# Masked multi-head attention followed by a top-two expert feed-forward layer

A Trainium2 kernel in raw Bass, and a series of changes to it. Each change is traced through the code, then its result is given.

A first loop, `stage_a`, normalises rows, transposes and projects them on the tensor engine, and leaves router logits and query/key norms through ScalarE squares, Pool sums and ScalarE roots. Attention then runs batch by batch: `project` fills a PSUM bank, VectorE's `prepare` scales it and builds split query/key tiles in `dup`, SP transposes these by DMA, and the tensor engine runs `scores` and `weigh` around ScalarE's exponentials and Pool's masks. Halfway through the batches, tokens sent to their two chosen experts pass through feed-forward tiles, and the results are combined with the attention output. Each engine follows its own instruction stream, and the streams are ordered only by counted semaphores such as `proj_done`, `proj_evac`, `dup_done` and `vp_ready`.

## The inputs

The reference program's inputs, by name, type and shape:

~~~text
L0_attn_x: float32 [16, 512, 128]
L0_attn_Wq: float32 [128, 128]
L0_attn_Wk: float32 [128, 128]
L0_attn_Wv: float32 [128, 128]
L0_attn_Wo: float32 [128, 128]
L0_ffn_Wr: float32 [8, 128]
L0_ffn_W1: float32 [8, 512, 128]
L0_ffn_b1: float32 [8, 512]
L0_ffn_W2: float32 [8, 128, 512]
L0_ffn_b2: float32 [8, 128]
~~~

## The kernel

This version passes the check below. Parts that the changes do not touch are left out, as marked.

~~~python
from contextlib import ExitStack
import concourse.bass as bass
from concourse import mybir
P = 128
ALU = mybir.AluOpType
ACT = mybir.ActivationFunctionType
AX = mybir.AxisListType
F32 = mybir.dt.float32
F16 = mybir.dt.float16
I32 = mybir.dt.int32
U16 = mybir.dt.uint16
def build(nc, x, Wq, Wk, Wv, Wo, Wr, W1, b1, W2_, b2, out):
    NB, N, D = x.shape
    E, M, _ = W1.shape
    H, DH = 16, D // 16
    TB = N // P
    T = NB * TB
    QH, NQ = 4, H // 4
    MC = M // P
    HP = P // 2
    TOPK = 2
    FJ = 2
    FT = FJ * P
    FSH = FT.bit_length() - 1
    FFN_TILES = (TOPK * NB * N + E * (FT - 1)) // FT
    SLOTS = FFN_TILES * FT
    HALF = NB // 2
    EARLY = (TOPK * HALF * N - E * (FT - 1) + FT - 1) // FT
    COVER = (TOPK * HALF * N + E * (FT - 1)) // FT
    RETURN0 = COVER + 2
    BACK0 = RETURN0 + 4
    MOVES = TB * TOPK
    MORE = MOVES + 1
    SENT = MOVES + MORE * (HALF - 1)
    LEAD = 4
    SCALE, NORM_EPS, LN_EPS = 8.0, 1e-12, 1e-5
    UP = 64.0
    NQK = 2 * H
    WV0, WEND = E + 2 * D, E + 3 * D
    B1C, W2C, B2C = M, M + MC, 2 * M + MC
    WX = B2C + D
    ST = 4 * TB
    SELECT = 11
    UN, UW = 12, 3 * N
    KEPT = [0, 1, 2, 3, 4, 5, 6, 2, 3, 4, 5, 6]
    TILE_AT = (0, 3, 1, 2)
    CHUNK = E * FT // P
    FULL = {1: [(0, HP, HP, N - HP), (3, 0, N - HP, HP)], 2: [(1, P + HP, P + HP, N - P - HP), (2, 0, 2 * P + HP, P + HP)]}
    MASK_AT = {1: 0, 2: P}
    PIECES = ["p0 p1 0A12", "p2 p3 0B12", "0A13 0B10 0A11", "0B13 0B11 0A10", "0B21 0A22 0B22", "0A23 0B20 0B23",
              "0A21 0A20 1A12", "1B13 1B12 1B10", "1A11 1A10 1A13", "1B11 1A21 1A20", "1B21 1B22 1B20", "1A22 1B23 1A23"]
    WHERE = {piece: (u, j) for u, unit in enumerate(PIECES) for j, piece in enumerate(unit.split())}
    CHUNKS = ["0p", "0A1", "0B1", "0B2", "0A2", "1p", "1A1", "1B1", "1B2", "1A2"]
    CN = len(CHUNKS)
# ... lines 55 to 57 left out
    LAST_USE = [max(c for c in range(CN) if u in units_of(CHUNKS[c])) for u in range(UN)]
    MASKS = []
# ... lines 60 to 62 left out
    MASKED = [sum(len(m) for m in MASKS[:u + 1]) for u in range(UN)]
    MN = MASKED[-1]
    WV_PARTS = [(0, 0, QH), (QH * DH, 2 * QH, QH)]
# ... lines 66 to 68 left out
    def row_group(piece):
        return int(piece[3]) if piece[1] == "A" else int(piece[3]) ^ 2
    VW = 2 * DH + 2
    with ExitStack() as ctx:
        def sb(name, shape, dt=F32):
            return ctx.enter_context(nc.sbuf_tensor(name, shape, dt))
        def sem(name):
            return ctx.enter_context(nc.semaphore(name))
        def sems(names):
            return [sem(n) for n in names.split()]
        def pair(name):
            return [sem(f"{name}{s}") for s in range(2)]
        def dram(name, shape, dt=F32):
            return nc.dram_tensor(name, shape, dt).ap()
# ... lines 83 to 177 left out
        psum = ctx.enter_context(nc.psum_tensor("psum", [P, 8, 512], F32))
# ... lines 179 to 208 left out
        def some(count):
            return not isinstance(count, int) or count > 0
        def counted_by(eng, count):
            return count if isinstance(count, int) else eng.to_reg(count)
        def known(i, value):
            return isinstance(i, int) and i == value
        def at(i, n=1):
            return slice(i, i + n) if isinstance(i, int) else bass.ds(i, n)
        def tile_of(b, i):
            return i if known(b, 0) else TILE_AT[i]
        def batch_rows(t, b):
            return t.rearrange("b (t p) d -> p (b t) d", p=P)[:, at(TB * b, TB), :]
        def batch_cols(b):
            return xn_cols.rearrange("b d n -> d b n")[:, at(b), :].rearrange("d b n -> d (b n)")
        def tile_rows(t, k):
            return t.rearrange("(u p) d -> p u d", p=P)[:, at(FJ * k, FJ), :]
        def stage_a(eng, step):
            for i in range(4):
                step(i, i % 2, i // 2)
            with eng.Fori(2, NB // 4 - 1) as j:
                step(2 * j, 0, j)
                step(2 * j + 1, 1, j)
            for i in range(NB // 2 - 2, NB // 2):
                step(i, i % 2, i // 2)
# ... lines 233 to 257 left out
        def _(sp):
# ... lines 259 to 277 left out
            def step(i, par, j):
                if not known(i, 0):
                    store(i - 1, 1 - par)
                load_weights(i)
                if not (known(i, NB // 2 - 2) or known(i, NB // 2 - 1)):
                    load_x(i + 2, par)
# ... lines 284 to 292 left out
            def load_xt(b):
                if some(TB * b):
                    sp.wait_ge(proj_done, TB * b)
                sp.dma_start(xt[:], batch_cols(b)).then_inc(xt_in, 16)
            sp.wait_ge(cols_out[0][0], 16 * (NB // 4))
# ... lines 298 to 308 left out
            spare = slot_x[TOPK * T * P:SLOTS, :].rearrange("(p r) d -> p (r d)", p=P)
            sp.dma_start(spare, blank.bitcast(U16)[:, 0:2 * D * (SLOTS // P - TOPK * T)]).then_inc(spared, 16)
            for s in range(2):
                for par in range(2):
# ... lines 313 to 318 left out
            def turn_qk(b, i, par):
                t = tile_of(b, i)
                tiles, units = counted_by(sp, TB * b + i + 1), counted_by(sp, UN * (b - 1))
                sp.wait_ge(made, 1)
                sp.wait_ge(dup_done, tiles)
                if some(b - 1):
                    sp.wait_ge(scored, units)
                sp.wait_ge(made, 1)
                to = qks[:, par].rearrange("p s q n -> p (s q) n")[:, :, t * P:(t + 1) * P]
                sp.dma_start_transpose(to, dup[:, t].rearrange("p s h c -> p (s h c)")).then_inc(qk_turned[t], 16)
            for t in range(TB):
                turn_qk(0, t, 0)
            sp.wait_ge(norms_ready, NB)
            load_rows(0, 0)
            load_rows(1, 1)
# ... lines 334 to 355 left out
            def body(b, par, second=False, last=False):
                if not last:
                    for t in range(TB):
                        if not second:
                            rows_due(b, t)
                        if t == TB - 1 and known(b, HALF - 1):
                            first_tiles()
                        turn_qk(b + 1, t, 1 - par)
                    if not (known(b, HALF - 1) or known(b, NB - 2)):
                        load_xt(b + 2)
                if not second:
                    rows_due(b, TB)
                else:
                    if not known(b, HALF):
                        count = counted_by(sp, MOVES * (b - 1))
                        sp.wait_ge(made, 1)
                        sp.wait_ge(combined, count)
                        store_out(b - HALF - 1)
                        store_out(b - 2)
# ... lines 375 to 379 left out
                def step(k, s):
                    if isinstance(k, int) and k + 3 == EARLY:
                        for j in range(2):
                            sp.wait_ge(moved[j], 8 * MOVES * NB)
                    if not isinstance(k, int) or k + 3 < FFN_TILES:
                        load_tile(k + 3, 1 - s)
                    if not known(k, 0):
                        store_tile(k - 1, 1 - s)
                    if known(k, 3):
                        load_xt(HALF + 1)
                    if isinstance(k, int) and k < 4:
                        load_acc(T // 2 + T // 8 * k, T // 8)
                    if isinstance(k, int) and k in (0, 3, 6, 9, 13, 16):
                        m = HALF + 2 + (0, 3, 6, 9, 13, 16).index(k)
                        load_rows(m, m % 2)
# ... lines 395 to 413 left out
        def _(pool):
# ... lines 415 to 424 left out
            pool.memset(weight[:], 1.0)
            pool.memset(ones[:], 1.0).then_inc(made, 1)
            pool.wait_ge(made, 1)
            for m in (identf, identh):
                pool.affine_select(out=m[:], in_=m[:], compare_op=ALU.is_equal, fill=0.0, base=0,
# ... lines 430 to 432 left out
            pool.affine_select(out=barred[:], in_=barred[:], compare_op=ALU.is_ge, fill=-60000.0, base=HP,
                               pattern=[[1, HP]], channel_multiplier=-1).then_inc(made, 1)
            pool.affine_select(out=my_expert[:], in_=my_expert[:], compare_op=ALU.is_ge, fill=0.0, base=0,
                               pattern=[[-P // E, E]], channel_multiplier=1).then_inc(blank_made, 1)
# ... lines 437 to 446 left out
            pool.affine_select(out=my_expert[:], in_=my_expert[:], compare_op=ALU.is_gt, fill=0.0, base=P // E,
                               pattern=[[P // E, E]], channel_multiplier=-1)
            pool.memset(cnt[:], 0.0).then_inc(made, 1)
            pool.memset(blank, 0.0).then_inc(blank_made, 1)
            pool.wait_ge(residue_ready, 2)
# ... lines 452 to 457 left out
            def sum_squares(i, par):
# ... lines 459 to 461 left out
                for s in range(2):
                    b = 2 * i + s
                    src = sq[:, par, s].rearrange("p t (h d) -> p t h d", d=DH)
                    count = counted_by(pool, TB * (b + 1))
                    pool.wait_ge(made, 1)
                    pool.wait_ge(sq_ready, count)
                    if some(b):
                        count = counted_by(pool, b)
                        pool.wait_ge(ss_ready, count)
                    pool.tensor_tensor(half_sums, src[:, :, :, 0:4], src[:, :, :, 4:8], ALU.add).then_inc(halves, 1)
                    pool.wait_ge(halves, 2 * b + 1)
# ... lines 473 to 475 left out
                    if some(b - 1):
                        pool.wait_ge(norms_ready, b - 1)
                    pool.tensor_tensor(sums[:, s], quarter_sums[:, :, :, 0], quarter_sums[:, :, :, 1], ALU.add)\
                        .then_inc(ss_ready, 1)
            def step(i, par, j):
                if not known(i, 0):
                    sum_squares(i - 1, 1 - par)
# ... lines 483 to 499 left out
            def move(m, j, o, back, early=False):
                if o == 0:
# ... lines 502 to 504 left out
                    if back:
                        pool.tensor_copy(idx[:, j], slots[:, at(TB * m, TB), :]).then_inc(idx_ready, 1)
                        count = counted_by(pool, m + 1)
                        pool.wait_ge(made, 1)
                        pool.wait_ge(idx_ready, count)
                        count = counted_by(pool, MOVES * (m - 1))
                        pool.wait_ge(made, 1)
                        if some(count):
                            pool.wait_ge(combined, count)
# ... lines 514 to 522 left out
            def exps_done(count):
                count = counted_by(pool, count)
                pool.wait_ge(made, 1)
                pool.wait_ge(exp_done, count)
            def mask(b, k):
# ... lines 528 to 534 left out
            SENDS = (0, 1, 3, 4, 5, 6, 8, 9, 11)
            BACKS = (0, 1, 3, 4, 6, 7, 9, 10)
# ... lines 537 to 540 left out
            def body(b, par, second=False, last=False):
                if known(b, HALF):
                    for s in range(2):
                        pool.wait_ge(y_out[s], 16 * ((FFN_TILES + 1 - s) // 2))
                for k in range(UN):
                    mask(b, k)
                    if known(b, 0) and k == 1:
                        pad_last_tiles()
                    if known(b, 0) and k == 5:
                        pool.wait_ge(routed, 1)
                        pool.wait_ge(padded, 16)
                    if not second and not known(b, 0):
                        send(b, k)
                        continue
                    order = [[BACKS.index(u)] if u in BACKS else [] for u in range(UN)]
                    if known(b, 0):
                        order = [[], [], [], [], [], [0], [1, 2], [3], [4, 5], [6], [7], []]
                    if last:
                        order = [[0, 1], [2, 3], [4, 5], [6, 7]] + [[]] * (UN - 4)
                    for o in order[k]:
                        move(b, par, o, second)
            def at_tile(k, phase):
                if phase == 0:
                    if some(k - 1):
                        count = counted_by(pool, k - 1)
                        pool.wait_ge(made, 1)
                        pool.wait_ge(y_done, count)
                elif phase == 3:
                    count = counted_by(pool, MC * (k + 1))
                    pool.wait_ge(made, 1)
                    pool.wait_ge(gelu_done, count)
                else:
                    count = counted_by(pool, 2 * k + phase)
                    pool.wait_ge(made, 1)
                    pool.wait_ge(hid_done, count)
            def paced(m, j, k, back):
# ... lines 577 to 603 left out
        def _(act):
            def deviation(i):
                for s in range(2):
                    act.wait_ge(mv_ready, 2 * i + s + 1)
                    act.activation(std[:, s], mv[:, s, :, 1], ACT.Sqrt).then_inc(std_ready, 1)
            def part_rows(i, s):
                act.wait_ge(xn_ready, 2 * i + s + 1)
                if some(16 * i):
                    act.wait_ge(rows_out[s], 16 * i)
                act.copy(split[:, s], whole[:, s]).then_inc(split_done, 1)
            def squares(i, par, s):
                for t in range(TB):
                    tile = TB * (2 * i + s) + t
                    if t == 0 and some(2 * i + s - 3):
                        act.wait_ge(ss_ready, 2 * i + s - 3)
                    act.wait_ge(joint_done, tile + 1)
                    act.activation(sq[:, par, s, t, :], psum[:, 2 + t, E:WV0], ACT.Square)
                    act.copy(logits[:, at(tile), :], psum[:, 2 + t, 0:E].rearrange("p (a e) -> p a e", a=1))\
                        .then_inc(sq_ready, 1)
            def roots(i):
                for s in range(2):
                    act.wait_ge(ss_ready, 2 * i + s + 1)
                    act.activation(norms[:, at(TB * (2 * i + s), TB), :], sums[:, s], ACT.Sqrt, scale=1.0 / UP ** 2)\
                        .then_inc(norms_ready, 1)
            def step(i, par, j):
                for s in range(2):
                    act.wait_ge(tr_done, 2 * i + s + 1)
                    if some(16 * j):
                        act.wait_ge(cols_out[par][s], 16 * j)
                        act.wait_ge(joint_done, TB * (2 * i + s - 3))
                    act.copy(xts[:, par, s], psum[:, s, :]).then_inc(xts_ready, 1)
                part_rows(i, 0)
                if not (known(i, 0) or known(i, 1) or known(i, 2)):
                    roots(i - 3)
                if not known(i, 0):
                    squares(i - 1, 1 - par, 0)
                if not known(i, NB // 2 - 1):
                    deviation(i + 1)
                part_rows(i, 1)
                if not known(i, 0):
                    squares(i - 1, 1 - par, 1)
                for k in range(2):
                    act.wait_ge(wtr_done, 2 * i + k + 1)
                    w = wexp[:, at(i), k * W2C:k * W2C + M]
                    act.copy(w, psum[:, 6 + k, :].rearrange("p (a m) -> p a m", a=1)).then_inc(wt_ready, 1)
            deviation(0)
            stage_a(act, step)
            roots(NB // 2 - 3)
            for s in range(2):
                squares(NB // 2 - 1, 1, s)
            for i in range(NB // 2 - 2, NB // 2):
                roots(i)
            def body(b, par, second=False, last=False):
                for k in range(UN):
                    act.wait_ge(scored, UN * b + k + 1)
                    sharing = [u for u in range(UN) if KEPT[u] == KEPT[k]]
                    if sharing[0] < k:
                        act.wait_ge(weighed, CN * b + LAST_USE[sharing[0]] + 1)
                    elif not known(b, 0):
                        act.wait_ge(weighed, CN * (b - 1) + LAST_USE[sharing[-1]] + 1)
                    act.activation(prob[:, KEPT[k], :], score[k % 2], ACT.Exp, scale=SCALE / UP ** 2)\
                        .then_inc(exp_done, 1)
            def gelus(k, s):
                for c in range(MC):
                    if c % 2 == 0:
                        act.wait_ge(hid_done, 2 * k + c // 2 + 1)
                    if c == 0:
                        if some(k - 1):
                            act.wait_ge(y_done, k - 1)
                    act.activation(hs[:, s, c, :], psum[:, 2 * s + c // 2, (c % 2) * FT:(c % 2 + 1) * FT],
                                   ACT.Gelu, bias=ws[:, s, B1C + c:B1C + c + 1]).then_inc(gelu_done, 1)
            def between():
                act.wait_ge(selected, T // ST)
                act.activation(gapx[:, 0, :], gap[:], ACT.Exp).then_inc(gap_exp, 1)
                expert_tiles(act, gelus)
            attention(act, body, between)
        @block.tensor
        def _(pe):
            pe.wait_ge(made, 2)
            def joint(i, par):
                for s in range(2):
                    pe.wait_ge(xts_ready, 2 * i + s + 1)
                    for t in range(TB):
                        tile = TB * (2 * i + s) + t
                        if some(tile - TB + 1):
                            pe.wait_ge(sq_ready, tile - TB + 1)
                        pe.matmul(psum[:, 2 + t, 0:WV0], xts[:, par, s, t * P:(t + 1) * P], wall[:, 0:WV0],
                                  start=True, stop=True).then_inc(joint_done, 1)
            def step(i, par, j):
                for s in range(2):
                    pe.wait_ge(xn_ready, 2 * i + s + 1)
                    if some(2 * i + s - 1):
                        pe.wait_ge(xts_ready, 2 * i + s - 1)
                    for t in range(TB):
                        mm = pe.transpose(psum[:, s, t * P:(t + 1) * P], xns[:, s, t, :], identf[:])
                    mm.then_inc(tr_done, 1)
                if known(i, 1):
                    pe.wait_ge(w_in, 48)
                if not known(i, 0):
                    joint(i - 1, 1 - par)
                pe.wait_ge(wn_in, 32 * (i + 1))
                if some(2 * i):
                    pe.wait_ge(wt_ready, 2 * i)
                for c in range(MC):
                    mm = pe.transpose(psum[:, 6, c * P:(c + 1) * P], w1n[:, c, :], identf[:])
                mm.then_inc(wtr_done, 1)
                for c in range(MC):
                    mm = pe.transpose(psum[:, 7, c * P:(c + 1) * P], w2n[:, c * P:(c + 1) * P], identf[:])
                mm.then_inc(wtr_done, 1)
            stage_a(pe, step)
            def project(b, i):
                t = tile_of(b, i)
                if i == 0:
                    pe.wait_ge(xt_in, 16 * (b + 1))
                if not known(b, 0):
                    if i == 0 and known(b, 1):
                        pe.wait_ge(ranks_read, 1)
                    if i == 0 and some(b - 2):
                        pe.wait_ge(added, b - 2)
                    pe.wait_ge(proj_evac, TB * b + i)
                bank = psum[:, t, :] if known(b, 0) else psum[:, 7, :]
                pe.matmul(bank[:, 0:3 * D], xt[:, t * P:(t + 1) * P], wall[:, E:WEND], start=True, stop=True)\
                    .then_inc(proj_done, 1)
            pairs = [v[:, i].rearrange("p (m j) x -> p m (j x)", j=2) for i in range(2)]
            def queries(ap, kt, first, cols):
                ap = ap[:, first:first + cols]
                return ap.rearrange("p (a c) -> p a c", c=HP)[:, ::-1, :] if kt == 2 else ap
            def scores(b, par, k):
                n = UN * b + k
                if k == 0:
                    for t in range(TB):
                        pe.wait_ge(qk_turned[t], 16 * (b + 1))
                if some(n - 1):
                    pe.wait_ge(exp_done, n - 1)
                s = score[k % 2]
                names = PIECES[k].split()
                if names[0][0] == "p":
                    bias = barred[:].rearrange("p (a c) -> p a c", a=1).broadcast_to([P, 2 * TB, HP])
# ... lines 742 to 761 left out
            def weigh(b, par, c):
                chunk = CHUNKS[c]
                o = int(chunk[0])
                if c == 0:
                    pe.wait_ge(proj_evac, TB * (b + 1))
                    if known(b, 0):
                        pe.wait_ge(counts_read, 1)
                if c in (0, 5) and some(2 * b + o):
                    pe.wait_ge(o_evac, 2 * b + o)
                if chunk[1] == "p":
                    pe.wait_ge(exp_done, UN * b + 2)
                    pe.wait_ge(vp_ready, b + 1)
                    for kt in range(TB):
                        for g in range(QH):
                            u, j = WHERE[f"p{g}"]
                            col = j * N + (TB * o + kt) * HP
                            mm = pe.matmul(ps_o[32 * g:32 * g + VW, kt * P:kt * P + HP],
                                           vp[:, par, kt * H // 2 + QH * o + g, :], prob[:, KEPT[u], col:col + HP],
                                           start=(kt == 0), stop=False,
                                           skip_group_check=True)
                else:
                    pe.wait_ge(masked, MN * b + MASKED[max(units_of(chunk))])
                    for i in range(2):
                        kt, col, first, cols = FULL[int(chunk[2])][i]
                        for g in range(QH):
                            u, j = WHERE[f"{chunk}{g}"]
                            odd = (DH + 1) * (chunk[1] == "B")
                            mm = pe.matmul(queries(ps_o[32 * g:32 * g + VW], kt, first, cols),
                                           pairs[par][:, kt * H // 2 + QH * o + g, odd:odd + VW],
                                           prob[:, KEPT[u], j * N + col:j * N + col + cols],
                                           start=False, stop=(c in (4, CN - 1) and i == 1),
                                           skip_group_check=True)
                mm.then_inc(weighed, 1)
            def out_project(b, projected):
                pe.wait_ge(ot_ready, b + 1)
                pe.wait_ge(proj_evac, projected)
                for t in range(TB):
                    mm = pe.matmul(ps_out[:, t * D:(t + 1) * D], ot[:, t * P:(t + 1) * P], wo[:],
# ... lines 800 to 810 left out
            pe.wait_ge(wt_ready, 2 * (NB // 2))
            pe.transpose(psum[:, 5, 0:E * MC], b1n[:], identf[0:E * MC, 0:E * MC]).then_inc(btr_done, 1)
            pe.wait_ge(bt_ready, 1)
            pe.wait_ge(proj_evac, TB)
            scores(0, 0, 0)
            pe.wait_ge(selected, T // ST)
            flat_both = both[:].rearrange("p t e -> p (t e)")
            for c in range(T * E // P):
# ... lines 819 to 836 left out
            def first_batch():
                for k in range(3, UN):
# ... lines 839 to 841 left out
                    elif k == 4:
                        project(1, 0)
                    elif k in (5, 6, 7):
                        weigh(0, 0, k - 4)
                    elif k == 8:
                        project(1, 1)
                    elif k == 9:
                        weigh(0, 0, 4)
                        project(1, 2)
                    elif k == 10:
                        weigh(0, 0, 5)
                        weigh(0, 0, 6)
                    else:
                        project(1, 3)
                        weigh(0, 0, 7)
            def body(b, par, second=False, last=False):
                if known(b, HALF):
                    pe.wait_ge(gelu_done, MC * FFN_TILES)
                    pe.wait_ge(ys_ready, FFN_TILES)
                fresh = known(b, 0) or known(b, HALF)
                if known(b, 0):
                    first_batch()
                    return
                for k in range(UN):
                    scores(b, par, k)
                    if k == 1 and not last:
                        project(b + 1, 0)
                    elif k == 2 and not fresh:
                        weigh(b - 1, 1 - par, 8)
                    elif k == 3:
                        if not fresh:
                            weigh(b - 1, 1 - par, 9)
                        if not last:
                            project(b + 1, 1)
                    elif k == 4:
                        weigh(b, par, 0)
                    elif k == 5:
                        if not last:
                            project(b + 1, 2)
                        weigh(b, par, 1)
                    elif k == 6:
                        weigh(b, par, 2)
                    elif k == 7:
                        if not last:
                            project(b + 1, 3)
                        weigh(b, par, 3)
                    elif k == 8 and known(b, 1):
                        pe.wait_ge(pick_ready, 1)
                        pe.wait_ge(proj_evac, TB * (b + 2))
                        pe.matmul(ps_pick, pick[:], identh[:, 0:FFN_TILES], start=True, stop=True).then_inc(picked, 1)
                    elif k == 9:
                        weigh(b, par, 4)
                        if known(b, 1):
                            pe.wait_ge(wo_in, 16 * 4 * QH)
                            pe.wait_ge(plan_ready, 1)
                        out_project(b - 1, TB * (b + 1) if last else TB * (b + 2))
                    elif k == 10:
                        weigh(b, par, 5)
                        weigh(b, par, 6)
                    elif k == 11:
                        weigh(b, par, 7)
            def between():
                for c in range(8, CN):
                    weigh(HALF - 1, 1, c)
                def hidden(k, s):
# ... lines 907 to 910 left out
                    for c in range(MC):
                        mm = pe.matmul(psum[:, 2 * s + c // 2, (c % 2) * FT:(c % 2 + 1) * FT],
                                       ws[:, s, c * P:(c + 1) * P], xgt[:, s, :], start=True, stop=True)
                        if c % 2:
                            mm.then_inc(hid_done, 1)
                def outputs(k, s):
# ... lines 917 to 920 left out
                    for j in range(FJ):
                        for c in range(MC):
                            mm = pe.matmul(psum[:, 4 + s, j * D:(j + 1) * D], hs[:, s, c, j * P:(j + 1) * P],
                                           ws[:, s, W2C + c * D:W2C + (c + 1) * D],
                                           start=(c == 0), stop=(c == MC - 1))
                    mm.then_inc(y_done, 1)
                def step(k, s):
                    hidden(k, s)
                    if not known(k, 0):
                        outputs(k - 1, 1 - s)
# ... lines 931 to 943 left out
        def _(dve):
            back_t = back[:].rearrange("p (a e) -> p a e", a=1).broadcast_to([P, ST, E])
            def by_expert(ap):
                return ap.rearrange("p (t a) -> p t a", a=1).broadcast_to([P, ST, E])
            def select(h, c):
                tiles = at(ST * h, ST)
                src = spent[:] if c else logits[:, tiles, :]
                k = SELECT * h + 6 * c
                if c == 0:
                    count = counted_by(dve, ST * (h + 1))
                    dve.wait_ge(made, 1)
                    dve.wait_ge(sq_ready, count)
                    if some(h):
                        dve.wait_ge(selected, h)
                else:
                    dve.wait_ge(sel, k)
                dve.tensor_reduce(top[:, c], src, AX.X, ALU.max).then_inc(sel, 1)
                dve.wait_ge(sel, k + 1)
                dve.tensor_tensor(mark[:], src, by_expert(top[:, c]), ALU.is_equal).then_inc(sel, 1)
                dve.wait_ge(sel, k + 2)
                dve.tensor_tensor(mark[:], mark[:], back_t, ALU.mult).then_inc(sel, 1)
                dve.wait_ge(sel, k + 3)
                dve.tensor_reduce(rank[:, c], mark[:], AX.X, ALU.max).then_inc(sel, 1)
                dve.wait_ge(sel, k + 4)
                dve.tensor_tensor(hot[:, c, tiles, :], mark[:], by_expert(rank[:, c]), ALU.is_equal).then_inc(sel, 1)
                dve.wait_ge(sel, k + 5)
                if c == 0:
                    dve.scalar_tensor_tensor(out=spent[:], in0=hot[:, 0, tiles, :], scalar=-3.0e38, in1=src,
                                             op0=ALU.mult, op1=ALU.add).then_inc(sel, 1)
                else:
                    dve.tensor_tensor(both[:, tiles, :], hot[:, 0, tiles, :], hot[:, 1, tiles, :], ALU.add)
                    dve.tensor_tensor(gap[:, tiles], top[:, 1], top[:, 0], ALU.subtract).then_inc(selected, 1)
            def statistics(i, par, j):
# ... lines 977 to 983 left out
                for s in range(2):
                    count = counted_by(dve, 2 * i + s + 1)
                    dve.wait_ge(made, 1)
                    dve.wait_ge(stats, count)
                    if some(2 * i + s - 1):
# ... lines 989 to 1012 left out
            def step(i, par, j):
                normalise(i, par)
                if not known(i, NB // 2 - 1):
                    statistics(i + 1, 1 - par, j + par)
                if known(i, 3):
                    dve.wait_ge(made, 3)
                if par == 1 and not known(i, 1):
                    select(j - 1, 0)
                if par == 0 and not (known(i, 0) or known(i, 2)):
                    select(j - 2, 1)
            statistics(0, 0, 0)
            dve.wait_ge(made, 2)
            dve.tensor_reduce(mark[:, 0, :], identf[:].rearrange("p (j e) -> p e j", e=E), AX.X, ALU.add)\
                .then_inc(residue_ready, 1)
# ... lines 1027 to 1030 left out
            def next_step():
                nonlocal steps
                steps += 1
                return steps
            def scale_of(b, to):
                if some(TB * b) and not (isinstance(b, int) and b > HALF):
                    dve.wait_ge(qn_done, TB * b)
                dve.tensor_scalar(to, norms[:, at(TB * b, TB), :], NORM_EPS / UP, None, ALU.max).then_inc(rn_done, 1)
                dve.wait_ge(rn_done, 2 * b + 1)
                dve.reciprocal(to, to).then_inc(rn_done, 1)
            def unload(b, par, i, late=False):
                tile, t = TB * b + i, tile_of(b, i)
                if i == 0:
                    dve.wait_ge(rn_done, 2 * NB if late else 2 * b + 2)
                dve.wait_ge(proj_done, tile + 1)
                if some(tile):
                    dve.wait_ge(lo_done, tile)
                bank = psum[:, t, :] if known(b, 0) else psum[:, 7, :]
                scale = norms[:, at(TB * b + t), :].rearrange("p t (h a) -> p (t h) a", a=1) if late else \
                    rnb[:, t, :].rearrange("p (h a) -> p h a", a=1)
                scale = scale.broadcast_to([P, NQK, DH])
                dve.tensor_tensor(qn[:], bank[:, 0:2 * D].rearrange("p (h d) -> p h d", d=DH), scale, ALU.mult)\
                    .then_inc(qn_done, 1)
                if some(CN * (b - 2)):
                    dve.wait_ge(weighed, CN * (b - 2) + (CN - 1 if t in (0, 3) else CN))
                elif known(b, 2):
                    dve.wait_ge(weighed, CN - 1 if t in (0, 3) else CN)
                to = v[:, par, t * H:(t + 1) * H, 0:DH].rearrange("p (m j) d -> p j m d", j=2)
                dve.tensor_copy(to, bank[:, 2 * D:3 * D].rearrange("p (j m d) -> p j m d", j=2, d=DH)).then_inc(proj_evac, 1)
            def halve(b, i):
                tile, t = TB * b + i, tile_of(b, i)
                dve.wait_ge(qn_done, tile + 1)
                if some(b):
                    dve.wait_ge(qk_turned[t], 16 * b)
                whole_qk = qn[:].rearrange("p (s h) d -> p s h d", s=2)
                dve.tensor_copy(dup[:, t, :, :, 0:DH], whole_qk).then_inc(hi_done, 1)
                dve.wait_ge(hi_done, tile + 1)
                dve.tensor_tensor(dup[:, t, :, :, 3 * DH:4 * DH], whole_qk, dup[:, t, :, :, 0:DH], ALU.subtract)\
                    .then_inc(lo_done, 1)
                dve.wait_ge(lo_done, tile + 1)
                q_to = dup[:, t, 0].rearrange("p h (c d) -> p h c d", d=DH)
                k_to = dup[:, t, 1].rearrange("p h (c d) -> p h c d", d=DH)
                dve.tensor_copy(q_to[:, :, 1:3, :], q_to[:, :, ::-3, :])
                dve.tensor_copy(k_to[:, :, 1:3, :], k_to[:, :, ::3, :]).then_inc(dup_done, 1)
            def prepare(b, par, i, late=False):
                unload(b, par, i, late)
                halve(b, i)
            def share_values(b, par):
                if known(b, 0):
                    dve.wait_ge(vp_made, 3)
                dve.wait_ge(proj_evac, TB * (b + 1))
                first = v[0:HP, par].rearrange("p (m j) x -> p j m x", j=2)[:, 0, :, 0:DH]
                dve.tensor_copy(vp[0:HP, par, :, 0:DH], first)
                other = v[0:HP, par].rearrange("p (m j) x -> p j m x", j=2)[:, 1, :, 0:DH]
                dve.tensor_copy(vp[HP:P, par, :, DH + 1:2 * DH + 1], other).then_inc(vp_ready, 1)
            select(T // ST - 2, 1)
            dve.wait_ge(norms_ready, 1)
            scale_of(0, rnb[:])
            for t in range(TB):
                prepare(0, 0, t)
            dve.wait_ge(btr_done, 1)
            dve.tensor_copy(wexp[:, :, B1C:W2C], psum[:, 5, 0:E * MC].rearrange("p (e c) -> p e c", e=E))\
                .then_inc(bt_ready, 1)
            for c in range(TOPK):
                select(T // ST - 1, c)
            share_values(0, 0)
            dve.wait_ge(counted, 1)
            dve.tensor_copy(totals.rearrange("p c n -> p (c n)"), ps_o).then_inc(totals_read, 1)
            dve.wait_ge(counted, 2)
            def stepped(ins):
                ins.then_inc(r_step, 1)
                dve.wait_ge(r_step, next_step())
            stepped(dve.tensor_copy(counts[:], ps_o[:, 0:2 * E].rearrange("p (c e) -> p c e", c=2)))
            dve.sem_inc(counts_read, 1)
            dve.tensor_copy(cnti[:, 0], counts[:, 0])
            stepped(dve.tensor_scalar(cnti[:, 1:3], counts[:], float(FT - 1), None, ALU.add))
            stepped(dve.tensor_scalar(cnti[:], cnti[:], FSH, FSH, ALU.logical_shift_right, ALU.logical_shift_left))
            stepped(dve.tensor_copy(upto[:, 1:4], cnti[:]))
            sizes = cnt[:, 1, :, E:]
            stepped(dve.tensor_tensor(sizes, upto[:, 1:4], upto[:, 0:3], ALU.subtract))
            level, shift = 1, 1
            while shift < E:
                stepped(dve.tensor_tensor(cnt[:, level + 1, :, E:], cnt[:, level, :, E:],
                                          cnt[:, level, :, E - shift:2 * E - shift], ALU.add))
                level, shift = level + 1, 2 * shift
            running = cnt[:, level, :, E:]
            whole, part = running[:, 0, E - 1:E], running[:, 1, E - 1:E]
# ... lines 1118 to 1130 left out
            stepped(dve.tensor_tensor(last_end[:, 0], last_end[:, 0], my_expert[:], ALU.mult))
            with nc.allow_low_precision(reason="one number that isn't zero, and whole"):
                dve.tensor_reduce(pad_at[:], last_end[:, 0], AX.X, ALU.add).then_inc(pad_ready, 1)
            dve.wait_ge(placed, 1)
            dve.wait_ge(norms_ready, NB)
            ranks = ps_pc.rearrange("p (h t e) -> p h t e", h=2, e=E)
            ahead = logits[:].rearrange("p (h t) e -> p h t e", h=2)
# ... lines 1138 to 1190 left out
            def combine(m, j, part):
                for o in part:
                    c, t = o // TB, o % TB
                    if o == part[0]:
                        count = counted_by(dve, 8 * MOVES * (NB + m - j) + 16 * MOVES)
                        dve.wait_ge(made, 1)
                        dve.wait_ge(moved[j], count)
                    if c:
                        count = counted_by(dve, MOVES * m + o - TB + 1)
                        dve.wait_ge(made, 1)
                        dve.wait_ge(combined, count)
                    a = acc[:, at(TB * m + t), :]
# ... lines 1203 to 1205 left out
            def body(b, par, second=False, last=False):
                fresh = known(b, 0) or known(b, HALF)
                if not (second or known(b, HALF)):
                    scale_of(b + 1, rnb[:])
                if not last:
                    prepare(b + 1, 1 - par, 0, second)
                if not fresh:
                    evacuate(b - 1, 1)
                if last:
                    divide(b - 1, 1)
                    turn_divided(b - 1)
                else:
                    prepare(b + 1, 1 - par, 1, second)
                    if known(b, 0):
                        evacuate(0, 0)
                    prepare(b + 1, 1 - par, 2, second)
                    if not fresh:
                        divide(b - 1, 1)
                        turn_divided(b - 1)
                    prepare(b + 1, 1 - par, 3, second)
                if known(b, 0):
                    pick_tiles()
                else:
                    if known(b, 1):
                        write_plan()
                    evacuate(b, 0)
                divide(b, 0)
                if not last:
                    share_values(b + 1, 1 - par)
                if not known(b, 0):
                    add_attention(b - 1)
                if second and not known(b, HALF):
                    added_before = counted_by(dve, b)
                    dve.wait_ge(made, 1)
                    dve.wait_ge(added, added_before)
                    combine(b - 1, 1 - par, range(MOVES))
                if last:
                    combine(b, par, range(2))
            def between():
# ... lines 1245 to 1260 left out
                def copy_x(k, s):
                    landed = counted_by(dve, 8 * (k - s) + 16)
                    dve.wait_ge(made, 1)
                    dve.wait_ge(xg_in[s], landed)
                    if some(2 * (k - 1)):
# ... lines 1266 to 1285 left out
                def step(k, s):
                    more = not isinstance(k, int) or k + 1 < FFN_TILES
                    if more:
                        e = copy_w1(k + 1, 1 - s)
                        copy_x(k + 1, 1 - s)
                    if not known(k, 0):
                        copy_y(k - 1, 1 - s)
                    if more:
                        copy_w2(k + 1, 1 - s, e)
# ... lines 1295 to 1355 left out
_INS = ["L0_attn_x", "L0_attn_Wq", "L0_attn_Wk", "L0_attn_Wv", "L0_attn_Wo", "L0_ffn_Wr", "L0_ffn_W1", "L0_ffn_b1",
        "L0_ffn_W2", "L0_ffn_b2"]
def kernel(**inputs):
# ... lines 1359 to 1363 left out
    for name in _INS:
        a = _np.ascontiguousarray(inputs[name])
        arrays[f"in_{name}"] = a
        args.append(nc.dram_tensor(f"in_{name}", a.shape, mybir.dt.from_np(a.dtype), kind="ExternalInput").ap())
    shape = arrays["in_L0_attn_x"].shape
    args.append(nc.dram_tensor("out_0", shape, F32, kind="ExternalOutput").ap())
# ... lines 1370 to 1373 left out
~~~

## The check

Each version is built for the chip and then run in the instruction-level simulator with its race detector on. The run must end, and the outputs must be finite and agree with the reference within bounds. A version can fail by a data race (a PSUM bank conflict among them), a semaphore race, a deadlock, NaN or inf, wrong values, a read of memory that it has not written, or a refusal by the build. The simulator fills memory that was never written with NaN and refuses most reads of bytes that still belong to an earlier tile.

## Change 1, to the kernel above

~~~diff
--- before.py
+++ after.py
@@ -625,6 +625,10 @@
                     act.wait_ge(ss_ready, 2 * i + s + 1)
                     act.activation(norms[:, at(TB * (2 * i + s), TB), :], sums[:, s], ACT.Sqrt, scale=1.0 / UP ** 2)\
                         .then_inc(norms_ready, 1)
+            def root(b):
+                act.wait_ge(ss_ready, b + 1)
+                act.activation(norms[:, TB * b:TB * (b + 1), :], sums[:, b % 2], ACT.Sqrt, scale=1.0 / UP ** 2)\
+                    .then_inc(norms_ready, 1)
             def step(i, par, j):
                 for s in range(2):
                     act.wait_ge(tr_done, 2 * i + s + 1)
@@ -651,8 +655,22 @@
             roots(NB // 2 - 3)
             for s in range(2):
                 squares(NB // 2 - 1, 1, s)
-            for i in range(NB // 2 - 2, NB // 2):
-                roots(i)
+            def share_first(t):
+                act.wait_ge(proj_done, t + 1)
+                to = v[:, 0, t * H:(t + 1) * H, 0:DH].rearrange("p (m j) d -> p j m d", j=2)
+                act.copy(to, psum[:, t, 2 * D:3 * D].rearrange("p (j m d) -> p j m d", j=2, d=DH)).then_inc(proj_evac, 1)
+                act.wait_ge(lo_done, t + 1)
+                q_to = dup[:, t, 0].rearrange("p h (c d) -> p h c d", d=DH)
+                k_to = dup[:, t, 1].rearrange("p h (c d) -> p h c d", d=DH)
+                act.copy(q_to[:, :, 1:3, :], q_to[:, :, ::-3, :])
+                act.copy(k_to[:, :, 1:3, :], k_to[:, :, ::3, :]).then_inc(dup_done, 1)
+            act.wait_ge(made, 3)
+            for t in range(TB):
+                share_first(t)
+                if t < 2:
+                    root(NB - 4 + t)
+            for b in range(NB - 2, NB):
+                root(b)
             def body(b, par, second=False, last=False):
                 for k in range(UN):
                     act.wait_ge(scored, UN * b + k + 1)
@@ -1051,6 +1069,8 @@
                 scale = scale.broadcast_to([P, NQK, DH])
                 dve.tensor_tensor(qn[:], bank[:, 0:2 * D].rearrange("p (h d) -> p h d", d=DH), scale, ALU.mult)\
                     .then_inc(qn_done, 1)
+                if known(b, 0):
+                    return
                 if some(CN * (b - 2)):
                     dve.wait_ge(weighed, CN * (b - 2) + (CN - 1 if t in (0, 3) else CN))
                 elif known(b, 2):
@@ -1067,6 +1087,10 @@
                 dve.wait_ge(hi_done, tile + 1)
                 dve.tensor_tensor(dup[:, t, :, :, 3 * DH:4 * DH], whole_qk, dup[:, t, :, :, 0:DH], ALU.subtract)\
                     .then_inc(lo_done, 1)
+                if known(b, 0):
+                    return
+                if known(b, 1) and i == 0:
+                    dve.wait_ge(dup_done, TB)
                 dve.wait_ge(lo_done, tile + 1)
                 q_to = dup[:, t, 0].rearrange("p h (c d) -> p h c d", d=DH)
                 k_to = dup[:, t, 1].rearrange("p h (c d) -> p h c d", d=DH)
~~~

The change moves batch 0's copy into v and its last two dup copies from VectorE to a new ScalarE function share_first, gated on proj_done, and splits the last roots into per-batch root calls. Two things are to be checked: whether share_first's read of psum[:, t, :] never overlaps VectorE's qn multiply on that bank, and whether proj_evac and dup_done still cover every access their waiters rely on.

`share_first(t)` opens with `act.wait_ge(proj_done, t + 1)` and then copies `psum[:, t, 2 * D:3 * D]` into `v`. In `unload`, VectorE waits for `proj_done` at the same count, and its multiply into `qn` reads columns `0:2 * D` of `psum[:, t, :]`. At t = 0 one increment releases both. ScalarE's wait on VectorE's batch 0 work, `act.wait_ge(lo_done, t + 1)`, comes only after that copy, and VectorE's multiply waits for nothing that the copy raises.

Both instructions read all 128 partitions of bank 0. Disjoint columns do not separate them: the Trainium skill's PSUM page lists ScalarE and VectorE on one bank and quadrant as a collision, reads against reads included.

`proj_evac` rises with the `v` copy, which is what `share_values` reads. `dup_done` rises behind `lo_done`, hence behind `hi_done` and `qn_done`, so `turn_qk` takes finished tiles, and `scores` starts behind `qk_turned`. Those counts cover their waiters. The unordered pair is the two reads of bank 0, already at the first tile.

Verdict: it fails with a data race.

Result: the version failed with a data race.

~~~text
PsumBankConflict: PSUM bank conflict (core 0): Activation READ(psum) and the earlier DVE READ(psum) both use PSUM bank 0, partitions 0-31, and nothing orders them: the earlier instruction is DVE instruction #268 and engine Activation is only synchronized with DVE instructions through #252. Two engines may not access one 2048-byte PSUM bank within the same 32-partition quadrant at the same time, reads included and whether or not their bytes overlap (here partitions 0-127 on DVE and 0-127 on Activation): the bank is one single-ported RAM per partition and the hardware does not arbitrate. On trn2 the NEFF runs to completion and NRT reports TRAINIUM_NC_ERROR_TYPE_PSUM_COLLISION (NRT_EXEC_COMPLETED_WITH_ERR, code 1004), a colliding read can return corrupted data and a colliding Activation or DVE write is mostly dropped; measured for every pairing of a PE write, an Activation read or write and a DVE read or write in one block, clean across quadrants and across banks. Order the two with a semaphore wait, or put them on different banks. (neuron-cc's scheduler fences such pairs, in a pass concourse does not run; Tile serializes the accesses to each PSUM bank.)
[cut]
~~~

## Change 2, to the kernel above

~~~diff
--- before.py
+++ after.py
@@ -625,6 +625,10 @@
                     act.wait_ge(ss_ready, 2 * i + s + 1)
                     act.activation(norms[:, at(TB * (2 * i + s), TB), :], sums[:, s], ACT.Sqrt, scale=1.0 / UP ** 2)\
                         .then_inc(norms_ready, 1)
+            def root(b):
+                act.wait_ge(ss_ready, b + 1)
+                act.activation(norms[:, TB * b:TB * (b + 1), :], sums[:, b % 2], ACT.Sqrt, scale=1.0 / UP ** 2)\
+                    .then_inc(norms_ready, 1)
             def step(i, par, j):
                 for s in range(2):
                     act.wait_ge(tr_done, 2 * i + s + 1)
@@ -651,8 +655,22 @@
             roots(NB // 2 - 3)
             for s in range(2):
                 squares(NB // 2 - 1, 1, s)
-            for i in range(NB // 2 - 2, NB // 2):
-                roots(i)
+            def share_first(t):
+                act.wait_ge(qn_done, t + 1)
+                to = v[:, 0, t * H:(t + 1) * H, 0:DH].rearrange("p (m j) d -> p j m d", j=2)
+                act.copy(to, psum[:, t, 2 * D:3 * D].rearrange("p (j m d) -> p j m d", j=2, d=DH)).then_inc(proj_evac, 1)
+                act.wait_ge(lo_done, t + 1)
+                q_to = dup[:, t, 0].rearrange("p h (c d) -> p h c d", d=DH)
+                k_to = dup[:, t, 1].rearrange("p h (c d) -> p h c d", d=DH)
+                act.copy(q_to[:, :, 1:3, :], q_to[:, :, ::-3, :])
+                act.copy(k_to[:, :, 1:3, :], k_to[:, :, ::3, :]).then_inc(dup_done, 1)
+            act.wait_ge(made, 3)
+            for t in range(TB):
+                share_first(t)
+                if t < 2:
+                    root(NB - 4 + t)
+            for b in range(NB - 2, NB):
+                root(b)
             def body(b, par, second=False, last=False):
                 for k in range(UN):
                     act.wait_ge(scored, UN * b + k + 1)
@@ -1051,6 +1069,8 @@
                 scale = scale.broadcast_to([P, NQK, DH])
                 dve.tensor_tensor(qn[:], bank[:, 0:2 * D].rearrange("p (h d) -> p h d", d=DH), scale, ALU.mult)\
                     .then_inc(qn_done, 1)
+                if known(b, 0):
+                    return
                 if some(CN * (b - 2)):
                     dve.wait_ge(weighed, CN * (b - 2) + (CN - 1 if t in (0, 3) else CN))
                 elif known(b, 2):
@@ -1067,6 +1087,10 @@
                 dve.wait_ge(hi_done, tile + 1)
                 dve.tensor_tensor(dup[:, t, :, :, 3 * DH:4 * DH], whole_qk, dup[:, t, :, :, 0:DH], ALU.subtract)\
                     .then_inc(lo_done, 1)
+                if known(b, 0):
+                    return
+                if known(b, 1) and i == 0:
+                    dve.wait_ge(dup_done, TB)
                 dve.wait_ge(lo_done, tile + 1)
                 q_to = dup[:, t, 0].rearrange("p h (c d) -> p h c d", d=DH)
                 k_to = dup[:, t, 1].rearrange("p h (c d) -> p h c d", d=DH)
~~~

The change moves batch 0's copy into v and its last two dup copies from VectorE to a new ScalarE function share_first, gated on qn_done and lo_done, and interleaves per-batch root calls. Two things are to be checked: whether proj_evac and dup_done, now raised by two engines, still count tiles in order, and whether the waits among share_first, root, sum_squares and prepare close no cycle.

For batch 0, `unload` and `halve` return before their `proj_evac` and `dup_done` increments, and the four `share_first` calls give four of each. `act.wait_ge(qn_done, t + 1)` puts ScalarE's read of bank t behind VectorE's multiply there; `act.wait_ge(lo_done, t + 1)` puts the `dup` copies behind the subtraction, itself behind `hi_done`. VectorE's first own `proj_evac` increment follows `proj_done` 5, and `project(1, 0)` waits for `proj_evac` 4. Its first `dup_done` increment follows `dve.wait_ge(dup_done, TB)`. On both semaphores, increments 1 to 4 are ScalarE's and 5 onward VectorE's.

Up to `lo_done` 4, VectorE waits for `norms_ready` 1, `proj_done` up to 4 and its own counts; `project` for batch 0 waits for `xt_in` alone. None needs `share_first` or `root`.

`sum_squares` for batch b needs `norms_ready` b - 1. `roots(NB // 2 - 3)` brings it to NB - 4, enough for the sums of NB - 4 and NB - 3. The two interleaved `root` calls raise it to NB - 2, enough for the last two. Each wait points backwards, so no cycle closes.

Verdict: it passes the check.

Result: the version passed the check.

## Change 3, on top of change 2

~~~diff
--- before.py
+++ after.py
@@ -1112,12 +1112,11 @@
             scale_of(0, rnb[:])
             for t in range(TB):
                 prepare(0, 0, t)
+            for c in range(TOPK):
+                select(T // ST - 1, c)
             dve.wait_ge(btr_done, 1)
             dve.tensor_copy(wexp[:, :, B1C:W2C], psum[:, 5, 0:E * MC].rearrange("p (e c) -> p e c", e=E))\
                 .then_inc(bt_ready, 1)
-            for c in range(TOPK):
-                select(T // ST - 1, c)
-            share_values(0, 0)
             dve.wait_ge(counted, 1)
             dve.tensor_copy(totals.rearrange("p c n -> p (c n)"), ps_o).then_inc(totals_read, 1)
             dve.wait_ge(counted, 2)
~~~

The change performs the two select(T // ST - 1, c) calls before the copy out of psum bank 5 that raises bt_ready, and takes out the call share_values(0, 0). Two things are to be checked: whether those select calls wait on nothing that itself needs bt_ready, and whether vp[:, 0] is filled and vp_ready raised for batch 0 before weigh(0, 0, 0) needs them.

`select(T // ST - 1, 0)` waits for `made` at 1, for `sq_ready` at T, for `selected` at T // ST - 1 and for its own `sel` steps; the call with c = 1 waits for `sel` alone. `sq_ready` comes from `squares`, whose waits are `ss_ready` and `joint_done`, and `selected` comes from VectorE's earlier selects. None of these waits names `bt_ready`, so the new position holds.

`vp_ready` is raised by the last copy in `share_values`. `CHUNKS[0]` is "0p", so `weigh(0, 0, 0)` runs `pe.wait_ge(vp_ready, b + 1)`, a wait for 1, while the count is 0. The next call is `share_values(1, 1)` at the end of VectorE's `body` for batch 0. It waits for `proj_evac` 8, hence for the unload of batch 1's fourth tile, for `proj_done` 8 and for `project(1, 3)`.

That `project` is issued at k == 11, after `weigh(0, 0, 5)` at k == 10, and `CHUNKS[5]`, "1p", carries the same wait. The tensor engine therefore waits for a count that needs its own later matmul. That call would also fill `vp[:, 1]` and not `vp[:, 0]`, but the wait stops the read first.

Verdict: it deadlocks.

Result: the version deadlocked.

~~~text
DeadlockException: Deadlock detected!
simulate(): machine quiescent with 44 timeline(s) still parked — deadlock:
  core 0 I-1082: parked on SemWait { wait: SyncWait { sync_type: semaphore, id: 165, ant_name: Some("exp_done"), wait_mode: sem_ge_imm, wait_value: Some(5), wait_reg: None }, receive_overhead_ns: 35 }
  core 0 I-1084: parked on DeviceAcquire { device: Engine { engine: Pool, component: WAIT_STAGE }, role: OTHER, parts: DeviceParts { mask: 65535, mode: 0 } }
  core 0 I-235: parked on SemWait { wait: SyncWait { sync_type: semaphore, id: 159, ant_name: Some("dup_done"), wait_mode: sem_ge_imm, wait_value: Some(5), wait_reg: None }, receive_overhead_ns: 0 }
[cut]
~~~
